# A change to a kernel

A Trainium2 kernel in raw Bass. Each change is traced through the code before it is run; then its result is given, and at the end why.

## The inputs

The reference program's inputs, by name, type and shape:

~~~text
x: float32 [1250, 768]
src: int32 [41250]
dst: int32 [41250]
edge_weight: float32 [41250]
L0_gnn_Wd: float32 [768, 24]
L0_gnn_bd: float32 [24]
L0_gnn_Wu: float32 [24, 768]
L0_gnn_bu: float32 [768]
L0_gnn_W1: float32 [768, 256]
L0_gnn_b1: float32 [256]
L0_gnn_W2: float32 [256, 768]
L0_gnn_b2: float32 [768]
L0_ffn_ln_w: float32 [768]
L0_ffn_w_router: float32 [768, 16]
L0_ffn_wi: float32 [16, 768, 384]
L0_ffn_wo: float32 [16, 384, 768]
L1_gnn_W1: float32 [768, 768]
L1_gnn_a_src1: float32 [8, 96]
L1_gnn_a_dst1: float32 [8, 96]
L1_gnn_b1: float32 [768]
L1_gnn_W2: float32 [768, 768]
L1_gnn_a_src2: float32 [1, 768]
L1_gnn_a_dst2: float32 [1, 768]
L1_gnn_b2: float32 [768]
L1_ffn_Wqk: float32 [768, 1536]
L1_ffn_bqk: float32 [1536]
L1_ffn_Wv: float32 [3, 768, 256]
L1_ffn_bv: float32 [3, 256]
L1_ffn_conv_w: float32 [256, 1, 3]
L1_ffn_conv_b: float32 [256]
L1_ffn_glob: float32 [4, 256]
L1_ffn_pos_bias: float32 [64, 64]
L1_ffn_Wg1: float32 [768, 32]
L1_ffn_bg1: float32 [32]
L1_ffn_Wg2: float32 [32, 3]
L1_ffn_bg2: float32 [3]
L1_ffn_Wp: float32 [768, 768]
L1_ffn_bp: float32 [768]
~~~

## The kernel

This version passes the check below. Parts that the changes do not touch are left out, as marked.

~~~python
import math
from contextlib import ExitStack
import concourse.bass as bass
from concourse import mybir
F32 = mybir.dt.float32
BF16 = mybir.dt.bfloat16
I16 = mybir.dt.int16
I32 = mybir.dt.int32
U16 = mybir.dt.uint16
ALU = mybir.AluOpType
ACT = mybir.ActivationFunctionType
AX = mybir.AxisListType
N, D = 1250, 768
NT, T = 125, 10
K = D // 128
EPC, NC_E, EROWS = 125, 330, 110
EG = NC_E // EROWS
WIN = 25
NWIN = N // WIN
# ... lines 20 to 31 left out
def norm_and_turn(nc, name, src, dst, out, stat, eps_col, ident, ps, lo=None, src_in=None, consts=None, beside=None, banks=range(BANKS), early=None, shift=None):
    with ExitStack() as c:
# ... lines 34 to 50 left out
        def _(dve):
# ... lines 52 to 68 left out
            def norm(i):
# ... lines 70 to 75 left out
                for t in [t for t in by_dve if t // (T // 2) == i]:
                    nc.vector.tensor_scalar(dst[:, t, :], src[:, t, :], stat[:, t, 0:1], stat[:, t, 2:3],
                                            ALU.subtract, ALU.mult).then_inc(normed, 1)
# ... lines 79 to 96 left out
            if lo is not None:
                for g in range(len(groups)):
                    dve.wait_ge(hi_out, g + 1)
                    tensor, bank = place(g, lo)
                    nc.vector.tensor_tensor(tensor, bank, place(g, out)[0].bitcast(F32), ALU.subtract).then_inc(lo_out, 1)
# ... lines 102 to 155 left out
R = 24
# ... lines 157 to 159 left out
    def sb(name, shape, dt=F32):
        words = -(-math.prod(shape[1:]) * (2 if dt in (BF16, I16) else 4) // 32) * 8
        if taken[0] + words > slot.shape[1]:
            return c.enter_context(nc.sbuf_tensor(prefix + name, shape, dt))
        flat = slot[:shape[0], taken[0]:taken[0] + words]
        taken[0] += words
        flat = (flat if dt == F32 else flat.bitcast(dt))[:, 0:math.prod(shape[1:])]
        names = "abcd"[:len(shape) - 1]
        return flat.rearrange(f"p ({' '.join(names)}) -> p {' '.join(names)}", **dict(zip(names, shape[1:]))) if len(names) > 1 else flat
    return sb
def graph_inputs(nc, c, room, slot):
    sb = carve(nc, c, slot, "")
    g = {"wd": sb("c_wd", [128, K, R]), "wu": sb("c_wu", [R, D]), "bd": sb("c_bd", [96, 1]), "bu": sb("c_bu", [128, K]),
         "RT": sb("c_RT", [R + 1, N]), "wuT": sb("c_wuT", [128, K, R + 1]), "wr": sb("c_wr", [R + 1, H_GCN]),
         "w1": room[:, 0:K * H_GCN].rearrange("p (k h) -> p k h", k=K),
         "w2": room[:, K * H_GCN:K * H_GCN + 2 * D].rearrange("p (k d) -> p k d", k=2),
         "b1": room[:NT, 4 * D:4 * D + H_GCN], "b2": room[:NT, 5 * D:6 * D], "spare": room[:, 6 * D:8 * D],
         "raw": sb("g_raw", [EROWS, 2, EG, EPC], I32),
         "row": sb("g_row", [EROWS, 3, EG, EPC])}
    g.update({n: new_sem(nc, c, n) for n in ("edges_in", "low_in", "low_done", "low_out", "w1_in", "w2_in", "wuT_done", "wuT_out", "wr_done", "wr_out")})
    return g
def load_edges(sp, ins, g):
    for i, n in enumerate(("src", "dst")):
        sp.dma_start(g["raw"][:, i, :, :], ins[n].rearrange("(j p e) -> p j e", p=EROWS, e=EPC)).then_inc(g["edges_in"], 16)
    sp.dma_start(g["row"][:, 2, :, :], ins["edge_weight"].rearrange("(j p e) -> p j e", p=EROWS, e=EPC)).then_inc(g["edges_in"], 16)
def load_graph_weights(sp, ins, g):
    sp.dma_start(g["wd"][:], ins["L0_gnn_Wd"].rearrange("(k p) r -> p k r", p=128)).then_inc(g["low_in"], 16)
    sp.dma_start(g["wu"][:], ins["L0_gnn_Wu"]).then_inc(g["low_in"], 16)
    for i in range(len(CHUNKS)):
        sp.dma_start(g["bd"][32 * i:32 * i + R, :], ins["L0_gnn_bd"].rearrange("(r a) -> r a", a=1), allow_slow_non_contiguous=True).then_inc(g["low_in"], 16)
    sp.dma_start(g["bu"][:], ins["L0_gnn_bu"].rearrange("(k p) -> p k", p=128), allow_slow_non_contiguous=True).then_inc(g["low_in"], 16)
    sp.dma_start(g["w1"], ins["L0_gnn_W1"].rearrange("(k p) h -> p k h", p=128)).then_inc(g["w1_in"], 16)
def load_graph_weights_2(sp, ins, g):
    sp.dma_start(g["w2"], ins["L0_gnn_W2"].rearrange("(k p) d -> p k d", p=128)).then_inc(g["w2_in"], 16)
# ... lines 194 to 200 stand in the diff
    tab = {"A": A, "edge": sb("edge", [EPC, 5, NC_E + GR]), "dstf": sb("dstf", [EROWS, EG, EPC]), "srcf": sb("srcf", [EROWS, EG, EPC]), "hi": sb("hi", [EROWS, 2, EG, EPC]),
           "dlim": sb("dlim", [EROWS, 2, EG]), "lo_iota": sb("lo_iota", [EPC, 128], I16), "key_iota": sb("key_iota", [EPC, T, WIN], I16),
           "win_start": sb("win_start", [EPC, NWIN]), "chunk_no": sb("chunk_no", [EROWS, EG]), "zero_b": sb("zero_b", [EPC, 512], BF16),
# ... lines 204 to 210 stand in the diff
def edge_constants(nc, tab, ones):
    nc.gpsimd.memset(ones[:], 1.0).then_inc(tab["iotas"], 1)
    nc.gpsimd.iota(tab["lo_iota"][:], [[1, 128]], base=0, channel_multiplier=0).then_inc(tab["iotas"], 1)
    nc.gpsimd.iota(tab["key_iota"][:], [[N, T], [1, WIN]], base=0, channel_multiplier=0).then_inc(tab["iotas"], 1)
    nc.gpsimd.iota(tab["win_start"][:], [[WIN, NWIN]], base=0, channel_multiplier=0,
                   allow_small_or_imprecise_dtypes=True).then_inc(tab["iotas"], 1)
    nc.gpsimd.iota(tab["chunk_no"][:], [[EROWS, EG]], base=0, channel_multiplier=1,
                   allow_small_or_imprecise_dtypes=True).then_inc(tab["iotas"], 1)
    nc.gpsimd.memset(tab["zero_b"][:], 0.0).then_inc(tab["iotas"], 1)
def edge_rows(nc, dve, low, tab):
    raw, row, srcf, dstf, hi, dlim = low["raw"], low["row"], tab["srcf"], tab["dstf"], tab["hi"], tab["dlim"]
    dve.wait_ge(low["edges_in"], 48)
    nc.vector.tensor_copy(srcf[:], raw[:, 0])
    nc.vector.tensor_copy(dstf[:], raw[:, 1]).then_inc(tab["split"], 1)
    dve.wait_ge(tab["split"], 1)
    nc.vector.tensor_scalar(hi[:, 0], srcf[:], float(NT), None, ALU.is_ge).then_inc(tab["split"], 1)
    for t in range(2, T):
        dve.wait_ge(tab["split"], t)
        nc.vector.scalar_tensor_tensor(hi[:, (t + 1) % 2], srcf[:], float(NT * t), hi[:, t % 2],
# ... lines 230 to 232 left out
    nc.vector.scalar_tensor_tensor(row[:, 0], tile, -float(NT), srcf[:], ALU.mult, ALU.add)
    nc.vector.tensor_reduce(dlim[:, 0], dstf[:], AX.X, ALU.min)
    nc.vector.tensor_reduce(dlim[:, 1], dstf[:], AX.X, ALU.max)
    nc.vector.scalar_tensor_tensor(row[:, 1], tile, float(N), dstf[:], ALU.mult, ALU.add).then_inc(tab["rows_ready"], 1)
def edge_columns(nc, pe, low, tab, ident, ps):
    pe.wait_ge(tab["rows_ready"], 1)
    pe.wait_ge(low["edges_in"], 48)
    for i in range(3):
        for j in range(EG):
            last = nc.tensor.transpose(ps[:EPC, i, j * EROWS:(j + 1) * EROWS], low["row"][:, i, j, :], ident[:EROWS, :EROWS])
    last.then_inc(tab["cols_ready"], 1)
def edge_limits(nc, dve, tab, ps):
    iotas, rows_ready, cols_ready, marks_ready, lim_T, lim_sb, lim_T2, lims = (
        tab[n] for n in ("iotas", "rows_ready", "cols_ready", "marks_ready", "lim_T", "lim_sb", "lim_T2", "lims"))
    dlim, win_start, chunk_no, edge, wrest, wb, meets, part, marks, mark, lim, lim1, lim_i = (
        tab[n] for n in ("dlim", "win_start", "chunk_no", "edge", "wrest", "wb", "meets", "part", "marks", "mark", "lim", "lim1", "lim_i"))
    n = [0]
    def link(ins_):
        n[0] += 1
        ins_.then_inc(tab["limits"], 1)
        dve.wait_ge(tab["limits"], n[0])
    dve.wait_ge(iotas, 6)
    dve.wait_ge(rows_ready, 1)
    for j in range(EG):
        nc.vector.tensor_scalar(part[:, j], win_start[:EROWS], float(WIN - 1), dlim[:, 0, j:j + 1],
                                ALU.add, ALU.is_ge)
    for j in range(EG):
        link(nc.vector.tensor_scalar(meets[:, j], win_start[:EROWS], dlim[:, 1, j:j + 1], None, ALU.is_le))
# ... lines 261 to 263 left out
    link(nc.vector.scalar_tensor_tensor(marks[:, 0], meets[:], float(NC_E), marks[:, 1], ALU.mult, ALU.subtract))
    link(nc.vector.tensor_tensor(marks[:, 1], marks[:, 1], meets[:], ALU.add))
    link(nc.vector.tensor_tensor(mark[:], marks[:, :, 0], marks[:, :, 1], ALU.max))
    nc.vector.tensor_tensor(mark[:], mark[:], marks[:, :, 2], ALU.max).then_inc(marks_ready, 1)
    dve.wait_ge(cols_ready, 1)
    nc.vector.memset(edge[:, :, NC_E:], -1.0)
    nc.vector.tensor_copy(edge[:, 0, 0:NC_E], ps[:EPC, 0, 0:NC_E])
    nc.vector.tensor_copy(edge[:, 4, 0:NC_E], ps[:EPC, 1, 0:NC_E])
    link(nc.vector.tensor_copy(wrest[:], ps[:EPC, 2, 0:NC_E]))
    link(nc.vector.tensor_copy(wb[:], wrest[:]))
    link(nc.vector.tensor_copy(edge[:, 1, 0:NC_E], wb[:]))
    link(nc.vector.tensor_tensor(wrest[:], wrest[:], edge[:, 1, 0:NC_E], ALU.subtract))
    link(nc.vector.tensor_copy(wb[:], wrest[:]))
    link(nc.vector.tensor_copy(edge[:, 2, 0:NC_E], wb[:]))
    link(nc.vector.tensor_tensor(edge[:, 3, 0:NC_E], wrest[:], edge[:, 2, 0:NC_E], ALU.subtract))
    dve.wait_ge(lim_T, 1)
    for i in range(2):
        nc.vector.tensor_reduce(lim[:, i:i + 1], ps[:NWIN, 3, i * 128:i * 128 + EROWS], AX.X, ALU.max).then_inc(lim_sb, 1)
    dve.wait_ge(lim_T2, 1)
    link(nc.vector.tensor_copy(lim1[:, 2:4].rearrange("p a w -> p (a w)"),
                               ps[0:1, 3, 256:256 + 2 * NWIN]))
# ... lines 285 to 292 stand in the diff
    for i in range(2):
        last = nc.tensor.transpose(ps[:NWIN, 3, i * 128:i * 128 + EROWS], tab["mark"][:, i], ident[:EROWS, :EROWS])
    last.then_inc(tab["lim_T"], 1)
    pe.wait_ge(tab["lim_sb"], 2)
    for i in range(2):
        last = nc.tensor.transpose(ps[0:1, 3, 256 + i * NWIN:256 + (i + 1) * NWIN], tab["lim"][:, i:i + 1], ident[:NWIN, :NWIN])
    last.then_inc(tab["lim_T2"], 1)
def low_rank_up_turned(nc, pe, low, ident, ps):
    pe.wait_ge(low["low_in"], 96)
    for k in range(K):
        last = nc.tensor.transpose(ps[:, 3, k * R:(k + 1) * R], low["wu"][:, k * 128:(k + 1) * 128], ident[:R, :R])
    last.then_inc(low["wuT_done"], 1)
def low_rank_up_multiplied(nc, pe, low, ps):
    pe.wait_ge(low["wuT_out"], 2)
    pe.wait_ge(low["w1_in"], 16)
    for k in range(K):
        last = nc.tensor.matmul(ps[:R + 1, 4, 0:H_GCN], low["wuT"][:, k, :], low["w1"][:, k, :],
                                start=(k == 0), stop=(k == K - 1))
    last.then_inc(low["wr_done"], 1)
def low_rank_up_copies(nc, act, low, ps):
    act.wait_ge(low["low_in"], 96)
    nc.scalar.activation(low["wuT"][:, :, R], low["bu"][:], ACT.Copy).then_inc(low["wuT_out"], 1)
    act.wait_ge(low["wuT_done"], 1)
    nc.scalar.activation(low["wuT"][:, :, 0:R], ps[:, 3, 0:K * R].rearrange("p (k r) -> p k r", k=K), ACT.Copy).then_inc(low["wuT_out"], 1)
def low_rank_product_copy(nc, act, low, ps):
    act.wait_ge(low["wr_done"], 1)
    nc.scalar.activation(low["wr"][:], ps[:R + 1, 4, 0:H_GCN], ACT.Copy).then_inc(low["wr_out"], 1)
def dense_graph(nc, low, tab, cst, XT, MT, CT, ps):
    with ExitStack() as c:
        def sb(name, shape, dt=F32):
            return c.enter_context(nc.sbuf_tensor("g_" + name, shape, dt))
# ... lines 324 to 330 stand in the diff
        A = tab["A"]
        G = low["spare"][:EPC, 0:GR * T * WIN // 2].bitcast(BF16).rearrange("p (r g n) -> p r g n", r=2, g=HALF_GR)
# ... lines 333 to 344 stand in the diff
            return r
        def count(eng, r):
            return eng.snap(r, min_val=0, max_val=NWIN * (NC_E // GR + 1))
        def bounds(eng, name):
            pair = [eng.alloc_register(name + n) for n in ("_first", "_end")]
            set_bounds(eng, pair, 0)
            return pair
        def set_bounds(eng, pair, w):
            for r, value in zip(pair, limits(eng, w)):
                eng.reg_mov(r, value)
        def each_window(eng, w, pair, begun, work):
            with eng.Fori(eng.snap(pair[0], min_val=0, max_val=NC_E - 1), eng.snap(pair[1], min_val=1, max_val=NC_E), GR) as ch:
                work(ch, count(eng, begun))
                eng.reg_add(begun, begun, 1)
            set_bounds(eng, pair, w + 1)
        def pairs(x):
            return x.rearrange("p g (m two) -> p g m two", two=2)
        def pair_for_all(x, m):
            return x.unsqueeze(2).broadcast_to([EPC, HALF_GR, m, 2])
        def for_each_chunk(x, m):
            return x.rearrange("p (m two) -> p m two", two=2).unsqueeze(1).broadcast_to([EPC, HALF_GR, m, 2])
        @block.gpsimd
        def _(pool):
            pool.wait_ge(iotas, 6)
            pool.wait_ge(lims, 1)
            pool.sem_inc(hot_dve, 2)
            begun = counter(pool, "begun_pool")
            pair = bounds(pool, "bounds_pool")
            def fetch(ch, at):
                for h in range(2):
                    chunks = bass.ds(ch + h * HALF_GR, HALF_GR)
# ... lines 376 to 384 stand in the diff
            dve.wait_ge(iotas, 6)
# ... lines 386 to 393 stand in the diff
                    dve.wait_ge(used, at * 2 + (h + 1))
# ... lines 395 to 413 stand in the diff
                for g, (n0, nn) in enumerate(CHUNKS):
                    last = nc.tensor.matmul(ps[32 * g:32 * g + R, 5 + g, 0:nn], low["wd"][:, k, :], XT[:, k, n0:n0 + nn],
                                            start=(k == 0), stop=(k == K - 1))
                    if k == K - 1:
                        last.then_inc(low["low_done"], 1)
            pe.wait_ge(lims, 1)
            pe.wait_ge(iotas, 6)
            pe.sem_inc(used, 2)
            begun = counter(pe, "begun_pe")
            pair = bounds(pe, "bounds_pe")
            def windows(bank):
                sums = ps[:, bank, :]
                def accumulate(ch, at):
                    for h in range(2):
                        pe.wait_ge(hot_dve, at * 2 + (h + 3))
                        pe.wait_ge(hot_act, at * 2 + (h + 2))
                        for g in range(HALF_GR):
                            for i in range(4):
                                off = 256 * (i == 3)
                                last = nc.tensor.matmul(sums[:, off:off + T * WIN], A[:, h, i, g, :], G[:, h, g, :],
# ... lines 434 to 436 left out
            with pe.Fori(0, NWIN // 2) as w2:
                for half in range(2):
                    w = w2 * 2 + half
                    pe.wait_ge(win_out, w + 1)
                    nc.tensor.matmul(ps[:, 5 + half, 0:2], zero_b[:, 0:128], zero_b[:, 0:2], start=True, stop=True).then_inc(win_done, 1)
                    each_window(pe, w, pair, begun, windows(5 + half))
            nc.tensor.matmul(ps[:, 7, 0:2], zero_b[:, 0:128], zero_b[:, 0:2], start=True, stop=True).then_inc(win_done, 1)
        @block.scalar
        def _(act):
# ... lines 446 to 450 left out
            act.sem_inc(win_out, 2)
            act.wait_ge(lims, 1)
            act.sem_inc(hot_act, 1)
            begun = counter(act, "begun_act")
            pair = bounds(act, "bounds_act")
            def last_part(ch, at):
                act.wait_ge(hot_act, at * 2 + 1)
                nc.scalar.activation(act_edges[:], edge[:, 3, bass.ds(ch, GR)], ACT.Copy).then_inc(copied_act, 1)
                act.wait_ge(copied_act, at + 1)
                for h in range(2):
                    act.wait_ge(hot_one, at * 2 + (h + 1))
                    for g in range(HALF_GR):
                        n = h * HALF_GR + g
                        last = nc.scalar.activation(A[:, h, 2, g, :], A[:, h, 3, g, :], ACT.Copy, scale=act_edges[:, n:n + 1])
                    last.then_inc(hot_act, 1)
            def last_parts(w):
                each_window(act, w, pair, begun, last_part)
            def copy_out(w, bank):
                act.wait_ge(win_done, w + 2)
                for i, dense in enumerate((MT, CT)):
                    last = nc.scalar.activation(dense[:, :, bass.ds(w * WIN, WIN)],
                                                ps[:NT, bank, 256 * i:256 * i + T * WIN].rearrange("p (a w) -> p a w", a=T), ACT.Copy)
                last.then_inc(win_out, 1)
            last_parts(0)
            with act.Fori(0, NWIN // 2 - 1) as w2:
# ... lines 476 to 478 left out
            last_parts(NWIN - 1)
            copy_out(NWIN - 2, 5)
            copy_out(NWIN - 1, 6)
def gcn(nc, ins, low, XT, MT, X, W, stat, ones, ps, g, early, XN, eps_col, moe, ring):
    H = H_GCN
    with ExitStack() as c:
        def sb(name, shape, dt=F32):
            return c.enter_context(nc.sbuf_tensor("c_" + name, shape, dt))
        def sem(name):
            return new_sem(nc, c, "c_" + name)
# ... lines 489 to 501 left out
        S = store[:NT, 0:N]
        part_deg = sem("part_deg")
        self_loop, deg_done, std_done, dinv_done = (
            sem("self_loop"), sem("deg_done"), sem("std_done"), sem("dinv_done"))
        hw_done, hw_out, agg_done, agg_out, tmp_done = (
            sem("hw_done"), sem("hw_out"), sem("agg_done"), sem("agg_out"), sem("tmp_done"))
        aggT_done, aggT_out, y_done, y_out, bias_done = (
            sem("aggT_done"), sem("aggT_out"), sem("y_done"), sem("y_out"), sem("bias_done"))
        fold_in = [sem(f"fold_in{i}") for i in range(FR)]
        a_in, multiplied, folded = sem("a_in"), sem("multiplied"), sem("folded")
        mean_done, root_done, rstd_done, shift_done, normed, turned, t_out = (
            sem("mean_done"), sem("root_done"), sem("rstd_done"), sem("shift_done"), sem("normed"), sem("turned"), sem("t_out"))
# ... lines 514 to 516 left out
        def _(sp):
            load_pair(sp, ins, ring, 0)
            sp.wait_ge(hw_done, T)
            for layer in range(2):
                if layer:
                    sp.wait_ge(folded, K)
                for i, key in enumerate(("a_src", "a_dst")):
                    sp.dma_start(g["a"][:, i, :], ins[f"L1_gnn_{key}{layer + 1}"].rearrange("h c -> (h c)").partition_broadcast(128)).then_inc(a_in, 16)
# ... lines 525 to 637 left out
        def _(dve):
# ... lines 639 to 659 left out
            for k in range(K):
# ... lines 661 to 664 left out
                nc.vector.tensor_tensor(prod[:], fold_w[:, k % FR, :].unsqueeze(1).broadcast_to([128, 2, D]), g["a"], ALU.mult).then_inc(multiplied, 1)
# ... lines 666 to 681 left out
            nc.vector.tensor_tensor(moe["wrl"][:], moe["wr"][:], moe["lnwc"][:].unsqueeze(2).broadcast_to([128, K, E_MOE]), ALU.mult).then_inc(moe["wrl_done"], 1)
# ... lines 683 to 713 left out
def wait_for_pair(eng, ring, kind, q):
    j = STREAM.index((kind, q))
    eng.wait_ge(ring["in"][j % SLOTS], 32 * (j // SLOTS + 1))
def route(nc, ins, W, X, XN, XT, stat, eps6, moe, ps, normd, ring, g):
    with ExitStack() as c:
        def sb(name, shape, dt=F32):
            return c.enter_context(nc.sbuf_tensor("r_" + name, shape, dt))
        def sem(name):
            return new_sem(nc, c, "r_" + name)
# ... lines 723 to 736 left out
        made, v, stored = sem("made"), sem("v"), sem("stored")
        msq_done, rms_done, ms_done, scaled, added, logits_done = (
            sem("msq_done"), sem("rms_done"), sem("ms_done"), sem("scaled"), sem("added"), sem("logits_done"))
        lgT_done, lgT_out, lg_done, exp_in, exp_out, oh_done, cum_done, inv_in, inv_done = (
            sem("lgT_done"), sem("lgT_out"), sem("lg_done"), sem("exp_in"),
            sem("exp_out"), sem("oh_done"), sem("cum_done"), sem("inv_in"), sem("inv_done"))
# ... lines 743 to 807 left out
        def _(dve):
            n = [0]
            def link(ins_):
                n[0] += 1
                ins_.then_inc(v, 1)
                dve.wait_ge(v, n[0])
            def wide(a, m=E_MOE):
                return a.unsqueeze(2).broadcast_to([NT, T, m])
            def each(a):
                return a.unsqueeze(1).broadcast_to([NT, T, E_MOE])
# ... lines 818 to 834 left out
            nc.vector.tensor_tensor(lg[:], lg[:], wide(mx[:]), ALU.subtract).then_inc(exp_in, 1)
            dve.wait_ge(made, 2)
            link(nc.vector.tensor_tensor(oh[:], oh[:], each(down[:]), ALU.mult))
            link(nc.vector.tensor_reduce(sc[:], oh[:], AX.X, ALU.max))
            nc.vector.tensor_tensor(oh[:], each(down[:]), wide(sc[:]), ALU.is_equal).then_inc(oh_done, 1)
# ... lines 840 to 853 left out
            link(nc.vector.tensor_scalar(keep[:], p1[:], float(CAP), None, ALU.is_le))
            link(nc.vector.tensor_tensor(kept[:], node[:], keep[:].unsqueeze(1).broadcast_to([NT, 2, T]), ALU.mult))
            for i in range(2):
                nc.vector.tensor_tensor(owner[:, :, i, :], oh[:], wide(kept[:, i, :]), ALU.mult)
            for h in range(2):
                last = nc.vector.tensor_tensor(at_rank[:, :, h, :], rank[:].unsqueeze(1).broadcast_to([NT, T, CAP]),
                                               wide(p1[:], CAP), ALU.is_equal)
# ... lines 861 to 863 left out
            for h in range(2):
                rows = slice(h * CAP, (h + 1) * CAP)
                last = nc.vector.tensor_scalar(tokf[rows, :], tile[rows, :, h], float(NT), None, ALU.mult)
# ... lines 867 to 872 left out
            link(nc.vector.tensor_scalar(empty[:], tokf[:], 0.0, spare_row[:, 0:1], ALU.is_equal, ALU.mult))
            nc.vector.scalar_tensor_tensor(tok_out[:], tokf[:], -1.0, empty[:], ALU.add, ALU.add)
def experts(nc, ins, W, X, XN, XT, stat, eps_col, moe, ps, normd, ring, early, g):
    with ExitStack() as c:
        def sem(name):
            return new_sem(nc, c, "e_" + name)
# ... lines 879 to 885 left out
        gl = [sem(f"gl{q}") for q in range(PAIRS)]
        st = [sem(f"st{i}") for i in range(2)]
        bl = [sem(f"bl{t}") for t in range(T)]
        turned, xgT_out, up_done, relu_out, h_turned, hT_out, dn_done, dn_out, comb = (
            sem("turned"), sem("xgT_out"), sem("up_done"), sem("relu_out"), sem("h_turned"), sem("hT_out"),
            sem("dn_done"), sem("dn_out"), sem("comb"))
        mean_done, root_done, rstd_done, shift_done, normed, row_turned, row_out = (
            sem("mean_done"), sem("root_done"), sem("rstd_done"), sem("shift_done"), sem("normed"), sem("row_turned"), sem("row_out"))
# ... lines 894 to 898 left out
        def stored(eng):
            for i in range(2):
                eng.wait_ge(st[i], 16 * PAIRS // 2)
        def load_back(eng, t):
            for p0, p1 in ROWS:
                eng.dma_start(XN[p0:p1, t, :], normd[t * NT + p0:t * NT + p1, :]).then_inc(bl[t], 16)
# ... lines 905 to 918 left out
        def _(pool):
            for q in range(PAIRS):
                nc.gpsimd.indirect_dma_start(out=xg[:, q, :], out_offset=None, in_=normd[0:N, :],
                                             in_offset=bass.IndirectOffsetOnAxis(ap=tok_i[:, q:q + 1], axis=0)).then_inc(gl[q], 16)
            for q in range(PAIRS):
                pool.wait_ge(gl[q], 16)
            for q in range(PAIRS):
# ... lines 926 to 928 left out
                nc.gpsimd.indirect_dma_start(out=normd[:, :], out_offset=bass.IndirectOffsetOnAxis(ap=tok_out[:, q:q + 1], axis=0),
# ... lines 930 to 1053 left out
def gat_weights(nc, c):
    sb = lambda n, shape: c.enter_context(nc.sbuf_tensor("gat_" + n, shape, F32))
# ... lines 1056 to 1066 left out
def gat_rows(nc, c, name, heads):
    sb = lambda n, shape, dt=F32: c.enter_context(nc.sbuf_tensor(name + n, shape, dt))
# ... lines 1069 to 1093 left out
def row_maximum(nc, dve, rows, MN, h, t):
# ... lines 1095 to 1098 left out
    nc.vector.tensor_tensor_reduce(out=rows["junk"][:], in0=rows["srow"][:, h % SRING, :], in1=MN[:, t, :], scale=1.0, scalar=-BIG,
                                   op0=ALU.subtract, op1=ALU.max, accum_out=rows["mx"][:, h, t:t + 1]).then_inc(rows["mx_done"], 1)
def shift_columns(nc, dve, rows, al, heads, h):
# ... lines 1102 to 1104 left out
    nc.vector.scalar_tensor_tensor(low, m, -1.0, d, ALU.mult, ALU.subtract).then_inc(rows["sv"], 1)
# ... lines 1106 to 1110 left out
def gat_project(nc, name, w, w_in, wa, XT, hx, al, heads, MN, CT, ident, ps, first, rows, ald, abd, X=None, bias=None, P=None):
# ... lines 1112 to 1114 left out
    with ExitStack() as c:
        def sb(n, shape, dt=F32):
            return c.enter_context(nc.sbuf_tensor(name + n, shape, dt))
        def sem(n):
            return new_sem(nc, c, name + n)
        ones_done, bias_in, biased = sem("ones_done"), sem("bias_in"), sem("biased")
        h_done, h_out, m_done, m_out, m_out_dve = sem("h_done"), sem("h_out"), sem("m_done"), sem("m_out"), sem("m_out_dve")
        s_T, s_sb, s_st, al_T, al_sb = sem("s_T"), sem("s_sb"), sem("s_st"), sem("al_T"), sem("al_sb")
        eye_done, c1_done = sem("eye_done"), sem("c1_done")
# ... lines 1124 to 1141 left out
        def mask_copied(eng, i):
            s, q, n = groups[i]
            if on_dve(i):
                eng.wait_ge(m_out_dve, len([j for j in range(i + 1) if on_dve(j)]))
            else:
                eng.wait_ge(m_out, len([j for j in range(i + 1) if not on_dve(j)]))
# ... lines 1148 to 1273 left out
def gat_attention(nc, name, hx, heads, CT, ps, rows, abd, P, out):
    C = D // heads
    PR, GO = P.shape[1], 5
    with ExitStack() as c:
        def sb(n, shape, dt=F32):
            return c.enter_context(nc.sbuf_tensor(name + n, shape, dt))
        def sem(n):
            return new_sem(nc, c, name + n)
        rz = sb("rz", [NT, 2, T])
        v, w_done, o_done, rz_done, o_out = (
            sem("v"), sem("w_done"), sem("o_done"), sem("rz_done"), sem("o_out"))
# ... lines 1285 to 1294 left out
        def _(pe):
            for i, (h, s) in enumerate(steps):
# ... lines 1297 to 1299 left out
                for t in range(T):
                    bank, at = place(h, t)
                    last = nc.tensor.matmul(ps[:NT, bank, at:at + C + 1], P[:, i % PR, t * NT:(t + 1) * NT], hx[:, s, h, :],
                                            start=(s == 0 and t % GO == 0), stop=(s == T - 1), skip_group_check=True)
                last.then_inc(w_done, 1)
                if s == T - 1:
                    pe.wait_ge(w_done, i + 1)
                    pe.sem_inc(o_done, 1)
        @block.scalar
        def _(act):
            act.wait_ge(rows["scol_done"], 2)
            def scale(h, t):
                if t == 0:
                    act.wait_ge(rz_done, h + 1)
                bank, at = place(h, t)
                nc.scalar.activation(out[:, t, h * C:(h + 1) * C], ps[:NT, bank, at:at + C], ACT.Copy,
# ... lines 1316 to 1371 left out
def gat_attention_wide(nc, name, hx, CT, ps, rows, P, X, early):
    half = D // 2
    TOGETHER = 3
    with ExitStack() as c:
        def sem(n):
            return new_sem(nc, c, name + n)
        rz = c.enter_context(nc.sbuf_tensor(name + "rz", [NT, T], F32))
        v, o_done, o_out = sem("v"), sem("o_done"), sem("o_out")
# ... lines 1380 to 1468 left out
HD, E_ATT = 256, 3
F32R = mybir.dt.float32r
def expert_attention(nc, ins, XT, X, ident, ps, out, spare):
# ... lines 1472 to 1476 left out
    with ExitStack() as c:
        def sb(n, shape, dt=F32):
            return c.enter_context(nc.sbuf_tensor("a_" + n, shape, dt))
        def sem(n):
            return new_sem(nc, c, "a_" + n)
# ... lines 1482 to 1485 left out
        cw, cb = sb("cw", [128, 2, 3]), sb("cb", [128, 2])
        bg1 = sb("bg1", [32, 1])
        wg2, bg2 = sb("wg2", [32, E_ATT]), sb("bg2", [NT, E_ATT])
        lg, p, we = (spare[:, i * T * E_ATT:(i + 1) * T * E_ATT].rearrange("p (t e) -> p t e", t=T) for i in range(3))
        c1, c2, mg = (sb(x, [NT, T]) for x in ("c1", "c2", "mg"))
        qkh, qkl = sb("qkh", [128, 4, N + 2], F32R), sb("qkl", [128, 4, N + 2], F32R)
        vh, vl = sb("vh", [NT, T, HD], F32R), sb("vl", [NT, T, HD], F32R)
        E = sb("E", [128, 2, N])
        g1 = E[:32, 1, :]
        PTh, PTl = sb("PTh", [NT, PR, 4, NT + 1], F32R), sb("PTl", [NT, PR, 4, NT + 1], F32R)
        YTh, YTl = sb("YTh", [128, 2, 2, NT + 1], F32R), sb("YTl", [128, 2, 2, NT + 1], F32R)
        early = YTh[:].rearrange("p s m n -> p (s m n)")
        g1h, g1l = (early[:, i * K * 32:(i + 1) * K * 32].rearrange("p (k g) -> p k g", k=K) for i in range(2))
        wg1 = E[:, 0, 0:K * 32].rearrange("p (k g) -> p k g", k=K)
        outs = sb("outs", [NT, 3, HD])
        Y, wbv = outs[:, 0:2, :], outs[:, 2, :]
        bp = outs[:].rearrange("p a n -> p (a n)")
        eye_b, causal_b = sb("eye_b", [NT, NT], BF16), sb("causal_b", [NT, NT], BF16)
        MR = 4
# ... lines 1505 to 1511 stand in the diff
        s_done, m_done, x_done, tr_done, tr_hi, tr_lo, pv_done, y_out, o_done, o_out, stored = (
            sem("s_done"), sem("m_done"), sem("x_done"), sem("tr_done"), sem("tr_hi"), sem("tr_lo"), sem("pv_done"),
            sem("y_out"), sem("o_done"), sem("o_out"), sem("stored"))
        block = c.enter_context(nc.Block(no_gpsimd_drain=True))
        def blocks(i):
            return [(q, min(4, i + 1 - 4 * q)) for q in range(i // 4 + 1)]
        PJ = 12 + T
        order, pt_no, yt_at, pt_at = [], 0, {}, {}
        for e in range(E_ATT):
            for i in range(T + 1):
                if i < T:
                    for q, n in blocks(i):
                        pt_at[e, i, q] = (len(order), pt_no)
                        order.append(("P", e, i, q, n, pt_no))
                        pt_no += 1
                if i >= 1:
                    yt_at[e, i - 1] = len(order)
                    order.append(("Y", e, i - 1))
        score_banks, last_user, used_by, turn_no = {}, {}, {}, 0
# ... lines 1531 to 1547 left out
        V_STEP = {t: i for at in (V_BEFORE, V_AFTER) for i, ts in at.items() for t in ts}
# ... lines 1549 to 1552 left out
        def _(sp):
            def load(dst, src, small=False):
                sp.dma_start(dst, src, allow_slow_non_contiguous=small).then_inc(loaded, 16)
            sp.dma_start(wg1[:], ins["L1_ffn_Wg1"].rearrange("(k p) g -> p k g", p=128)).then_inc(wg1_loaded, 16)
            sp.dma_start(bg1[:], ins["L1_ffn_bg1"].rearrange("(g a) -> g a", a=1), allow_slow_non_contiguous=True).then_inc(bg1_loaded, 16)
# ... lines 1558 to 1587 left out
        def _(pool):
            def split_tile(n):
                pool.wait_ge(wraw[n % 2], 16 * (n // 2 + 1))
                if n >= WR:
                    e, j = divmod(n - WR, WT)
                    if j < 6:
                        pool.wait_ge(pj_done, e * PJ + (3 * j + 3 if j < 4 else PJ))
                    else:
                        pool.wait_ge(o_done, 2 * T * (e + 1))
                nc.gpsimd.tensor_copy(wh[:, n % WR, :], raw[:, n % 2, :]).then_inc(split_h, 1)
                pool.wait_ge(split_h, n + 1)
                nc.gpsimd.tensor_tensor(wl[:, n % WR, :], raw[:, n % 2, :], wh[:, n % WR, :].bitcast(F32),
                                        ALU.subtract).then_inc(split, 1)
            split_tile(0)
            split_tile(1)
            nc.gpsimd.memset(eye_b[:], 0.0).then_inc(masks, 1)
            nc.gpsimd.memset(causal_b[:], 0.0).then_inc(masks, 1)
            pool.wait_ge(masks, 2)
            nc.gpsimd.affine_select(out=eye_b[:], in_=eye_b[:], compare_op=ALU.not_equal, fill=1.0, base=0,
                                    pattern=[[-1, NT]], channel_multiplier=1).then_inc(masks, 1)
            nc.gpsimd.affine_select(out=causal_b[:], in_=causal_b[:], compare_op=ALU.is_ge, fill=-BIG, base=0,
                                    pattern=[[-1, NT]], channel_multiplier=1).then_inc(masks, 1)
# ... lines 1610 to 1615 stand in the diff
                split_tile(n)
            pool.wait_ge(split, E_ATT * WT)
        @block.tensor
        def _(pe):
            def three(out_, a, b, first, last):
                nc.tensor.matmul(out_, a[0], b[0], start=first, stop=False)
                nc.tensor.matmul(out_, a[0], b[1], start=False, stop=False)
                return nc.tensor.matmul(out_, a[1], b[0], start=False, stop=last)
            pe.wait_ge(gsplit, 2)
            for g, (n0, nn) in enumerate(CHUNKS):
                for k in range(K):
                    last = three(ps[:32, 3 + g, 0:nn], (g1h[:, k, :], g1l[:, k, :]),
                                 (xh[:, k, n0:n0 + nn], xl[:, k, n0:n0 + nn]), k == 0, k == K - 1)
                last.then_inc(g1_done, 1)
            def gate_scores():
                pe.wait_ge(g1_out, len(CHUNKS))
                pe.wait_ge(loaded, 16 * 7)
                for t in range(T):
                    last = nc.tensor.matmul(ps[:NT, 3, t * E_ATT:(t + 1) * E_ATT], g1[:, t * NT:(t + 1) * NT], wg2[:],
                                            start=True, stop=True)
                last.then_inc(g2_done, 1)
# ... lines 1637 to 1670 left out
            def scores(e, i):
# ... lines 1672 to 1677 left out
                for q, n in blocks(i):
                    bank = score_banks[i][q]
                    width = n * NT + n % 2
                    for m in range(2):
# ... lines 1682 to 1684 left out
                        if m == 0 and q == i // 4:
                            at = (i - 4 * q) * NT
                            nc.tensor.matmul(ps[:NT, bank, at:at + NT], eye_b[:], causal_b[:], start=False, stop=False,
# ... lines 1688 to 1780 left out
        def _(act):
            act.wait_ge(wg1_loaded, 16)
            nc.scalar.activation(g1h[:], wg1[:], ACT.Copy).then_inc(gsplit, 1)
            act.wait_ge(bg1_loaded, 16)
# ... lines 1785 to 1869 left out
        def _(dve):
            n_link = [0]
            def link(ins_):
                n_link[0] += 1
                ins_.then_inc(v, 1)
                dve.wait_ge(v, n_link[0])
            def each(a, m=E_ATT):
                return a.unsqueeze(2).broadcast_to([NT, T, m])
            for a in (qkh, qkl):
                nc.vector.memset(a[:, :, N:N + 2].bitcast(F32), 0.0)
            dve.wait_ge(gsplit, 1)
            nc.vector.tensor_tensor(g1l[:], wg1[:], g1h[:].bitcast(F32), ALU.subtract).then_inc(gsplit, 1)
            dve.wait_ge(loaded, 16 * 7)
            def gate():
                dve.wait_ge(g2_done, 1)
                link(nc.vector.tensor_tensor(lg[:], ps[:NT, 3, 0:T * E_ATT].rearrange("p (t e) -> p t e", t=T), bg2[:].unsqueeze(1).broadcast_to([NT, T, E_ATT]), ALU.add))
                link(nc.vector.tensor_reduce(mg[:], lg[:], AX.X, ALU.max))
                nc.vector.tensor_tensor(lg[:], lg[:], each(mg[:]), ALU.subtract).then_inc(e_in, 1)
                dve.wait_ge(e_out, 1)
                link(nc.vector.tensor_reduce(mg[:], p[:], AX.X, ALU.add))
                link(nc.vector.reciprocal(mg[:], mg[:]))
                nc.vector.tensor_tensor(p[:], p[:], each(mg[:]), ALU.mult).then_inc(e_in, 1)
                dve.wait_ge(e_out, 2)
                for e in range(E_ATT):
                    a, b = [x for x in range(E_ATT) if x != e]
                    link(nc.vector.tensor_tensor(c1[:], p[:, :, a], p[:, :, e], ALU.is_ge if a < e else ALU.is_gt))
                    link(nc.vector.tensor_tensor(c2[:], p[:, :, b], p[:, :, e], ALU.is_ge if b < e else ALU.is_gt))
                    link(nc.vector.tensor_tensor(c1[:], c1[:], c2[:], ALU.mult))
                    link(nc.vector.tensor_scalar(c1[:], c1[:], -1.0, 1.0, ALU.mult, ALU.add))
# ... lines 1899 to 1905 stand in the diff
                if m == 0:
                    dve.wait_ge(g2_done, 1)
                if m:
                    dve.wait_ge(conv_in, 1)
                    dve.wait_ge(pj_lo, 3)
                link(nc.vector.tensor_scalar(qc, q, cw[:, m, 1:2], cb[:, m:m + 1], ALU.mult, ALU.add))
                link(nc.vector.scalar_tensor_tensor(qc[:, 1:N], q[:, 0:N - 1], cw[:, m, 0:1], qc[:, 1:N], ALU.mult, ALU.add))
                nc.vector.scalar_tensor_tensor(qc[:, 0:N - 1], q[:, 1:N], cw[:, m, 2:3], qc[:, 0:N - 1], ALU.mult,
                                               ALU.add).then_inc(conv_done, 1)
                dve.wait_ge(conv_in, m + 1)
                nc.vector.tensor_tensor(qkl[:, m, 0:N], qc, qkh[:, m, 0:N].bitcast(F32), ALU.subtract).then_inc(pj_lo, 3)
            def maxima(e, i):
                z = e * T + i
                nq = len(blocks(i))
                for q, m in blocks(i):
                    dve.wait_ge(s_done, blocks_before(e, i) + q + 1)
                    last = nc.vector.tensor_reduce(mx[:, z % MR, q:q + 1], ps[:NT, score_banks[i][q], 0:m * NT], AX.X, ALU.max)
                link(last)
                src = mx[:, z % MR, 0:1]
# ... lines 1925 to 1928 left out
            def turned_lo(item):
# ... lines 1930 to 1932 left out
                if item[0] == "P":
                    _, e, i, q, n, no = item
                    nc.vector.tensor_tensor(PTl[:, no % PR, 0:n, 0:NT], bank[:NT, 0:n * NT].rearrange("p (j n) -> p j n", j=n),
                                            PTh[:, no % PR, 0:n, 0:NT].bitcast(F32), ALU.subtract).then_inc(tr_lo, 1)
                else:
                    _, e, i = item
                    z = e * T + i
                    nc.vector.tensor_tensor(YTl[:, z % 2, :, 0:NT], bank[:, 0:2 * NT].rearrange("p (j n) -> p j n", j=2),
                                            YTh[:, z % 2, :, 0:NT].bitcast(F32), ALU.subtract).then_inc(tr_lo, 1)
            def gate_scale(e, i):
# ... lines 1943 to 1949 left out
                nc.vector.tensor_scalar(wbv[:], bv[:, e, :], we[:, i, e:e + 1], None, ALU.mult)
# ... lines 1951 to 1955 left out
                link(nc.vector.tensor_tensor(rs[:, z % 2, 4:5], rs[:, z % 2, 4:5], we[:, i, e:e + 1], ALU.mult))
# ... lines 1957 to 1971 left out
            def projected_lo(e, j):
# ... lines 1973 to 1981 left out
                nc.vector.scalar_tensor_tensor(qkl[:, m, n0:n0 + nn], ps[:, pj_bank(i), 0:nn], bqk[:, b:b + 1],
                                               qkh[:, m, n0:n0 + nn].bitcast(F32), ALU.add, ALU.subtract).then_inc(pj_lo, 1)
            def value_lo(e, t):
                dve.wait_ge(pj_hi, e * PJ + 12 + t + 1)
                nc.vector.tensor_tensor(vl[:, t, :], v_place(t), vh[:, t, :].bitcast(F32), ALU.subtract).then_inc(pj_lo, 1)
# ... lines 1987 to 2022 left out
def program(nc, ins, out):
    with ExitStack() as c:
# ... lines 2025 to 2039 left out
        with ExitStack() as graph:
            CT = graph.enter_context(nc.sbuf_tensor("CT", [NT, T, N], U16))
            g = gat_weights(nc, graph)
            with ExitStack() as early:
# ... lines 2044 to 2046 left out
                for n in ("tok", "tok_out"):
                    moe[n] = early.enter_context(nc.sbuf_tensor("moe_" + n, [128, PAIRS], I32))
# ... lines 2049 to 2115 left out
            hx = by_node(A, D + 1).unsqueeze(2)
# ... lines 2117 to 2156 left out
~~~

## The check

Each version is built for the chip and then run in the instruction-level simulator with its race detector on. The run must end, and the outputs must be finite and agree with the reference within bounds. A version can fail by a data race, a semaphore race, a deadlock, NaN or inf, wrong values, a read of memory that it has not written, or a refusal by the build. The simulator fills memory that was never written with NaN and refuses most reads of bytes that still belong to an earlier tile.

## Change 1, to the kernel above

~~~diff
--- before.py
+++ after.py
@@ -194,7 +194,6 @@
     sp.dma_start(g["b1"], ins["L0_gnn_b1"].partition_broadcast(NT)).then_inc(g["w2_in"], 16)
     sp.dma_start(g["b2"], ins["L0_gnn_b2"].partition_broadcast(NT)).then_inc(g["w2_in"], 16)
 HALF_GR, GR = 4, 8
-PACK = 512
 def edge_tables(nc, c, low, slot):
     sb = carve(nc, c, slot, "g_")
     A = sb("A", [EPC, 2, 4, HALF_GR, 128], BF16)
@@ -204,7 +203,7 @@
            "wrest": sb("wrest", [EPC, NC_E]), "wb": sb("wb", [EPC, NC_E], BF16),
            "meets": sb("meets", [EROWS, EG, NWIN]), "part": sb("part", [EROWS, EG, NWIN]), "marks": sb("marks", [EROWS, 2, EG, NWIN]),
            "mark": sb("mark", [EROWS, 2, NWIN]), "lim": sb("lim", [NWIN, 2]), "lim1": sb("lim1", [1, 4, NWIN]),
-           "lim_i": sb("lim_i", [1, NWIN + 1], I32)}
+           "lim_i": sb("lim_i", [1, 2, NWIN + 1], I32)}
     tab.update({n: new_sem(nc, c, "g_" + n) for n in ("iotas", "split", "rows_ready", "cols_ready", "marks_ready", "lim_T", "lim_sb", "lim_T2",
                                                       "limits", "lims")})
     return tab
@@ -285,8 +284,9 @@
     link(nc.vector.tensor_scalar(lim1[:, 0], lim1[:, 2], -1.0, float(NC_E), ALU.mult, ALU.add))
     link(nc.vector.tensor_scalar(lim1[:, 0], lim1[:, 0], float(NC_E - 1), None, ALU.min))
     link(nc.vector.scalar_tensor_tensor(lim1[:, 1], lim1[:, 0], 1.0, lim1[:, 3], ALU.add, ALU.max))
-    nc.vector.memset(lim_i[:, NWIN:], PACK)
-    nc.vector.scalar_tensor_tensor(lim_i[:, 0:NWIN], lim1[:, 1], float(PACK), lim1[:, 0], ALU.mult, ALU.add).then_inc(lims, 1)
+    nc.vector.memset(lim_i[:, 0, NWIN:], 0)
+    nc.vector.memset(lim_i[:, 1, NWIN:], 1)
+    nc.vector.tensor_copy(lim_i[:, :, 0:NWIN], lim1[:, 0:2]).then_inc(lims, 1)
     dve.wait_ge(lims, 1)
 def edge_marks(nc, pe, tab, ident, ps):
     pe.wait_ge(tab["marks_ready"], 1)
@@ -324,7 +324,8 @@
         def sem(name):
             return new_sem(nc, c, "g_" + name)
         ident = cst["ident"]
-        lo_iota, key_iota, zero_b, edge, lim_i = (tab[n] for n in ("lo_iota", "key_iota", "zero_b", "edge", "lim_i"))
+        lo_iota, key_iota, zero_b, edge, lim_i, win_start = (tab[n] for n in ("lo_iota", "key_iota", "zero_b", "edge", "lim_i", "win_start"))
+        start_col, key_now = sb("start_col", [EPC, 1]), sb("key_now", [EPC, 2, HALF_GR])
         mine = sb("mine", [EPC, 2, 3, HALF_GR, 2], BF16)
         key = sb("key", [EPC, 2, HALF_GR, 2], I16)
         act_edges = sb("act_edges", [EPC, GR])
@@ -333,12 +334,11 @@
         iotas, lims = tab["iotas"], tab["lims"]
         hot_one, hot_dve, hot_act, used, win_done, win_out = (
             sem("hot_one"), sem("hot_dve"), sem("hot_act"), sem("used"), sem("win_done"), sem("win_out"))
-        copied, copied_act, moved, hot_key = sem("copied"), sem("copied_act"), sem("moved"), sem("hot_key")
+        copied, copied_act, started, fetched = sem("copied"), sem("copied_act"), sem("started"), sem("fetched")
         block = c.enter_context(nc.Block(no_gpsimd_drain=True))
         def limits(eng, w):
-            both = eng.value_load(lim_i[0:1, bass.ds(w, 1)], min_val=0, max_val=NC_E * (PACK + 1))
-            return (eng.snap(both % PACK, min_val=0, max_val=NC_E - 1),
-                    eng.snap(both // PACK, min_val=1, max_val=NC_E))
+            return (eng.value_load(lim_i[0:1, 0, bass.ds(w, 1)], min_val=0, max_val=NC_E - 1),
+                    eng.value_load(lim_i[0:1, 1, bass.ds(w, 1)], min_val=1, max_val=NC_E))
         def counter(eng, name):
             r = eng.alloc_register(name)
             eng.reg_mov(r, 0)
@@ -376,9 +376,13 @@
                     pool.wait_ge(hot_dve, at * 2 + (h + 1))
                     nc.gpsimd.tensor_copy(mine[:, h, :, :, :],
                                           edge[:, 0:3, chunks].unsqueeze(3).broadcast_to([EPC, 3, HALF_GR, 2])).then_inc(copied, 1)
-                    nc.gpsimd.tensor_copy(key[:, h, :, :],
-                                          edge[:, 4, chunks].unsqueeze(2).broadcast_to([EPC, HALF_GR, 2])).then_inc(copied, 1)
+                    nc.gpsimd.tensor_copy(key_now[:, h, :], edge[:, 4, chunks]).then_inc(fetched, 1)
+                    pool.wait_ge(fetched, at * 2 + (h + 1))
+                    nc.gpsimd.tensor_scalar(key[:, h, :, :], key_now[:, h, :].unsqueeze(2).broadcast_to([EPC, HALF_GR, 2]),
+                                            start_col[:, 0:1], None, ALU.subtract).then_inc(copied, 1)
             with pool.Fori(0, NWIN) as w:
+                nc.gpsimd.tensor_copy(start_col[:], win_start[:, bass.ds(w, 1)]).then_inc(started, 1)
+                pool.wait_ge(started, pool.snap(w + 1, min_val=1, max_val=NWIN))
                 each_window(pool, w, pair, begun, fetch)
         @block.vector
         def _(dve):
@@ -386,8 +390,6 @@
             dve.wait_ge(lims, 1)
             begun = counter(dve, "begun_dve")
             pair = bounds(dve, "bounds_dve")
-            shifts = counter(dve, "shifts")
-            dve.sem_inc(moved, 1)
             def one_hots(ch, at):
                 for h in range(2):
                     dve.wait_ge(copied, at * 4 + (2 * h + 2))
@@ -395,19 +397,14 @@
                     one = pairs(A[:, h, 3, :, :])
                     nc.vector.tensor_tensor(one, for_each_chunk(lo_iota[:], 64), pair_for_all(mine[:, h, 0], 64),
                                             ALU.is_equal).then_inc(hot_one, 1)
-                    if h == 0:
-                        dve.wait_ge(moved, dve.snap(shifts, min_val=0, max_val=NWIN) + 1)
                     nc.vector.tensor_tensor(pairs(G[:, h, :, :]), for_each_chunk(key_iota[:].rearrange("p a w -> p (a w)"), T * WIN // 2),
-                                            pair_for_all(key[:, h], T * WIN // 2), ALU.is_equal).then_inc(hot_key, 1)
+                                            pair_for_all(key[:, h], T * WIN // 2), ALU.is_equal)
                     dve.wait_ge(hot_one, at * 2 + (h + 1))
                     for p in range(2):
                         last = nc.vector.tensor_tensor(pairs(A[:, h, p, :, :]), one, pair_for_all(mine[:, h, 1 + p], 64), ALU.mult)
                     last.then_inc(hot_dve, 1)
             with dve.Fori(0, NWIN) as w:
                 each_window(dve, w, pair, begun, one_hots)
-                dve.wait_ge(hot_key, count(dve, begun) * 2)
-                nc.vector.tensor_scalar(key_iota[:], key_iota[:], float(WIN), None, ALU.add).then_inc(moved, 1)
-                dve.reg_add(shifts, shifts, 1)
         @block.tensor
         def _(pe):
             for k in range(K):
@@ -1505,7 +1502,7 @@
         mx, rs = sb("mx", [NT, MR, 5]), sb("rs", [NT, 2, 5])
         loaded, wraw, split_h, split, biased = (
             sem("loaded"), [sem("wraw0"), sem("wraw1")], sem("split_h"), sem("split"), sem("biased"))
-        wg1_loaded, bg1_loaded, g2_done = sem("wg1_loaded"), sem("bg1_loaded"), sem("g2_done")
+        wg1_loaded, bg1_loaded, g2_done, gate_done = sem("wg1_loaded"), sem("bg1_loaded"), sem("g2_done"), sem("gate_done")
         masks, gsplit, g1_done, g1_out, e_in, e_out, v = (
             sem("masks"), sem("gsplit"), sem("g1_done"), sem("g1_out"), sem("e_in"), sem("e_out"), sem("v"))
         pj_done, pj_hi, pj_lo, conv_in, conv_done = sem("pj_done"), sem("pj_hi"), sem("pj_lo"), sem("conv_in"), sem("conv_done")
@@ -1610,6 +1607,7 @@
             for n in range(2, 7):
                 split_tile(n)
             pool.wait_ge(loaded, 16 * 7)
+            pool.wait_ge(gate_done, 1)
             for t in range(T):
                 nc.gpsimd.tensor_tensor(X[:, t, :], X[:, t, :], bp[:], ALU.add).then_inc(biased, 1)
             for n in range(7, E_ATT * WT):
@@ -1899,7 +1897,8 @@
                     link(nc.vector.tensor_tensor(we[:, :, e], lg[:, :, e], c1[:], ALU.mult))
                 link(nc.vector.tensor_reduce(mg[:], we[:], AX.X, ALU.add))
                 link(nc.vector.reciprocal(mg[:], mg[:]))
-                link(nc.vector.tensor_tensor(we[:], we[:], each(mg[:]), ALU.mult))
+                nc.vector.tensor_tensor(we[:], we[:], each(mg[:]), ALU.mult).then_inc(gate_done, 1)
+                dve.wait_ge(gate_done, 1)
             def convolve(m):
                 q, qc = E[:, 0, :], E[:, 1, :]
                 dve.wait_ge(pj_hi, 3 * m + 3)
~~~

### Trace

1. The hunks in order.
 - `PACK` goes.
 - `lim_i` grows from [1, 51] to [1, 2, 51] I32.
 - `edge_limits` writes two memsets and a copy in place of the packed value.
 - `dense_graph` takes `win_start` and adds `start_col` [125, 1] and `key_now` [125, 2, 4].
 - Semaphores `moved` and `hot_key` go; `started` and `fetched` come.
 - `limits` does two `value_load` calls.
 - `fetch` makes `key` through `key_now` minus `start_col`; the pool's window loop fills `start_col`.
 - The DVE loses the `key_iota` shift and its waits.
 - `expert_attention` gets `gate_done`: the DVE increments it after `we`, and the pool waits for it before the bias add into `X`.

2. Limits. `lim1[:, 0:2]` is [1, 2, 50] and `lim_i[:, :, 0:NWIN]` is [1, 2, 50], so the shapes agree. Row 0 of `lim1` holds the first chunk, capped at 329. Row 1 is at least first + 1. `scalar_tensor_tensor(lim1[:, 1], ...)` is linked before the copy. The last `set_bounds` is at w = 50, where the memsets left 0 and 1, inside the declared ranges. Every engine waits `lims` 1. That increment sits on the copy, after both memsets on the same queue, just as the old memset stood before the packed write. This closes.

3. Space. `lim_i` rounds from 56 to 104 words, 192 bytes more. `start_col` and `key_now` add a few dozen bytes. The growth is small and the total cannot be formed from the printed lines.

4. Arithmetic of the key. `key_iota` is N*t + j, with j in 0..24 and a maximum of 11274. The key is N*tile + dst - 25w.
 - Window 0, dst 7, tile 3: 3757, which matches t = 3, j = 7.
 - Window 24, start 600, dst 612, tile 0: 12, a match.
 - Window 49, start 1225, dst 0, tile 1: 25. Could this alias tile 0? j stops at 24, so there is no match. Window 49 is the extreme case of such a match with the tile below, so no other window aliases that way.
 - Padding is -1 - start, always negative, so it never matches.
 All values are integers below 2^24 and fit I16. The moving `key_iota` gave the same equality. Values are right.

5. Operands on the pool. `tensor_scalar` reads SBUF fp32 with a [P, 1] fp32 scalar and writes I16 in SBUF, with no PSUM operand. `key_now[:, h, :]` broadcast to [125, 4, 2] matches `key[:, h]`. `win_start` is written by the pool's own iota, the fourth of the six `iotas` increments, and the pool waits for 6. The only other printed uses of `win_start` are reads in `edge_limits`. No unwritten read appears.

6. Counts of `copied` and `fetched`. Each half still increments `copied` twice, so at = 0 waits for 2 and 4, and at = 1 for 6 and 8, as `at * 4 + (2 * h + 2)` asks. `fetched` rises once per half: 1, 2, 3, 4, and the wait is `at * 2 + (h + 1)`. Only the pool increments it, so each wait means its own copy. `started` reaches w + 1: 1 at w = 0, 25 at w = 24, 50 at w = 49. No circular wait arises.

7. `key_now` between trips: may the write of trip at + 1 overtake the read of trip at? Before it stands `pool.wait_ge(hot_dve, at * 2 + (h + 1))`, with `pool.sem_inc(hot_dve, 2)` ahead of all. For trip 1, half 0 the value is 3, so the DVE has finished trip 0, half 0. That needed `copied` 2, the `tensor_scalar` that read `key_now[:, 0]`. The chain orders it. `key` and `mine` ride on the same chain.

8. `start_col` between windows: does any wait stand between the last reader of window w and the writer of w + 1? The last reader is the `tensor_scalar` of half 1, which increments `copied`. What follows on the pool is `begun` arithmetic, `set_bounds` with two register loads, the loop branch, then `nc.gpsimd.tensor_copy(start_col[:], win_start[:, bass.ds(w, 1)])`. With one trip in window 0, the reader brings `copied` to 4, and the pool never waits for it there. The last wait passed, `fetched` 2, covers only the copy in front of that reader. The next `hot_dve` wait is inside `fetch`, after the write. `pool.wait_ge(started, ...)` orders the new write before later reads, but not old reads before the write. Nothing but queue position separates this read and write.

9. Is queue position enough? By the Trainium skill's "GPSIMD Engine Reference", consecutive Pool instructions are no barrier between cores, while one core starts its next instruction after finishing its own share. Reader and writer touch the same partitions, so each core probably keeps them in order on silicon. The question is whether the check's race detector accepts that. The code treats this pattern as needing a semaphore:
 - `act.wait_ge(hot_act, at * 2 + 1)` before ScalarE rewrites `act_edges`, which ScalarE alone reads.
 - the removed `dve.wait_ge(hot_key, count(dve, begun) * 2)` before the DVE shifts `key_iota`.
 - `dve.wait_ge(pj_lo, 3)` before `convolve(1)` overwrites `qc`.
 All order an engine's own earlier reads before its own write. The `start_col` copy has no such wait. This stays a likely data race, not a proven one.

10. Removed shift. Waits on `moved` and `hot_key` went with their increments; no printed line still uses them. `key_iota` is constant after `iotas`. `G` no longer has its own increment, but the PE never waited on `hot_key`. It waits for `hot_dve`, carried by the last multiply, later in the DVE's strict FIFO. For the overwrite of `G`, `dve.wait_ge(used, at * 2 + (h + 1))` still guards. The `hot_one` wait before the multiplies stays. This closes.

11. `gate_done`. The DVE increments once and waits 1, replacing one `link`. `n_link` and `v` both drop by one, so later links agree. The pool now waits for the gate before the adds. The gate needs `g2_done`, which needs `g1_out`, `loaded` 112 and the gate matmuls, then `e_out`. The pool has issued tiles 0 to 6 before waiting. A cycle would need the gate to sit behind a tile of 7 or more or behind a wait on `biased`. `convolve(0)` waits `g2_done`, so the gate scores are early on the PE. Where `gate()` is called is left out. The printed lines show no cycle, and the added wait on `gate_done`, which a single DVE increment raises, makes no race.

12. Weighing. Values, shapes, limits and counts hold. The one open access is the rewrite of `start_col` at each window's start while the previous window's last subtract is unwaited. It recurs on every window from w = 1, on every schedule, if the detector asks for a semaphore inside one engine. If it accepts in-order reads before writes on one queue, the version passes. Three deliberate waits of this kind tilt the forecast to a data race.

Verdict before the run: it fails with a data race (chance of passing: 45 in 100).

### Result

The version failed with a data race.

~~~text
RaceCondition: Single-core race (core 0)
WRITE(g_start_col) without proper synchronization with prior op READ(g_start_col) which is Pool instruction #24, but this WRITE is only synchronized with Pool instructions through #23.
Prior Instruction I-546 :  PL TensorScalarPtr wait:S[g_fetched]>=R[Pool_tmp_528] out=[dt.int16@g_key_set+8:[[16, 125], [1, 8]]] in=[dt.float32@g_key_now_set+4:[[8, 125], [1, 4], [0, 2]], dt.float32@g_start_col_set:[[1, 125], [1, 1]]] op0=AluOpType.subtract reverse0=False op1=AluOpType.bypass reverse1=False apply_transpose=False is_tensor_scalar_addr=False is_scalar_tensor_tensor=False is_tensor_tensor_scan=False negate_second_output=False  update:S[g_copied]++1
Current Instruction I-488 :  PL TensorCopy out=[dt.float32@g_start_col_set:[[1, 125], [1, 1]]] in=[dt.float32@g_win_start_set:R[Pool_tmp_491][[50, 125], [1, 1]]]  update:S[g_started]++1
~~~

## Trying a fix

Step 8 found this fault: the message's WRITE I-488 is the window loop's `start_col` copy, and its READ I-546, Pool instruction #24, is the subtract raising `g_copied`. Synchronization reaches only #23. The repair needs a wait for `copied` at four increments per trip.

~~~diff
--- before.py
+++ after.py
@@ -385,4 +385,5 @@
                 pool.wait_ge(started, pool.snap(w + 1, min_val=1, max_val=NWIN))
                 each_window(pool, w, pair, begun, fetch)
+                pool.wait_ge(copied, count(pool, begun) * 4)
         @block.vector
         def _(dve):
~~~

After a window, `begun` counts all trips so far and each trip raises `copied` four times, so the wait covers the window's last subtract before `start_col` is rewritten. Only the pool's own earlier instructions raise `copied`, and those need nothing from the next window, so no cycle arises. No space is added. The remaining risk is a fault behind this one, most likely around `gate_done`, since the place of `gate()` is left out. Chance of passing: 86 in 100.

The patched version passed the check.

The run confirms that no second fault follows, including around `gate_done`, the forecast's guess at left-out lines; the patched version was not run on a chip. The wait removes the reported race: `begun * 4` counts the last subtract that reads `start_col`. It keeps the whole change.

## Why change 1 failed

The message supplies the deciding rule: Pool queue position does not count as synchronization. Before the change, the table rewritten once per window was `key_iota`, and the removed wait on `hot_key` guarded it.

Reader and writer both start at partition 0 with 125 partitions, so the same core serves each partition in both. The GPSIMD page says a core starts the next instruction once its share of the last is done, so by that page only the checker objects, and the patch's wait answers the checker rather than a fault that the page predicts on a chip (neither version was run on one).

The trace in hindsight. Steps 8 and 9 decided it, and they hold: step 9 left open whether the detector accepts queue order, and the message settles that it does not. Recounted: 104 - 56 = 48 words or 192 bytes, key 3757, 612 - 600 = 12, 1250 - 1225 = 25. Step 3 left the space total open, and step 11 partly guessed, since the place where `gate()` is called is left out. The failed run settled neither the `gate_done` order nor its "no cycle"; the patched version keeps those lines and passes.

To carry over. When a change adds a single scratch buffer that an engine rewrites in a loop, check that some wait before the rewrite, direct or through another engine as for `key_now`, or, for a reader on the same engine, an explicit drain, covers the buffer's last reader in the previous trip, even when reader and writer share the Pool queue. A wait on the instruction just before that reader does not cover it.
